# A change to a kernel

A Trainium2 kernel in raw Bass. Each change is traced through the code before it is run; then its result is given, and at the end why.

## The inputs

The reference program's inputs, by name, type and shape:

~~~text
x: float32 [16, 256, 256]
ctx_1024: float32 [16, 256, 256]
condB_tau: float32 [16]
fside_BxS2_0: float32 [16, 256]
L0_xcond_Wq: float32 [256, 256]
L0_xcond_bq: float32 [256]
L0_xcond_Wk: float32 [256, 256]
L0_xcond_bk: float32 [256]
L0_xcond_Wv: float32 [256, 256]
L0_xcond_bv: float32 [256]
L0_xcond_Wo: float32 [256, 256]
L0_xcond_bo: float32 [256]
L0_ffn_proj_w: float32 [8, 256]
L0_ffn_proj_b: float32 [8]
L0_ffn_expert_bias: float32 [8]
L0_ffn_fc1_w: float32 [8, 512, 256]
L0_ffn_fc1_b: float32 [8, 512]
L0_ffn_fc2_w: float32 [8, 256, 512]
L0_ffn_fc2_b: float32 [8, 256]
L0_ffn_sh1_w: float32 [1024, 256]
L0_ffn_sh1_b: float32 [1024]
L0_ffn_sh2_w: float32 [256, 1024]
L0_ffn_sh2_b: float32 [256]
~~~

## The kernel

This version passes the check below. Parts that the changes do not touch are left out, as marked.

~~~python
from contextlib import ExitStack
import numpy as np
import concourse.bass as bass
from concourse import mybir
F32 = mybir.dt.float32
F32R = mybir.dt.float32r
BF16 = mybir.dt.bfloat16
U32 = mybir.dt.uint32
ALU = mybir.AluOpType
ACT = mybir.ActivationFunctionType
AX_X = mybir.AxisListType.X
P = 128
B, S, D, H = 16, 256, 256, 16
DK = D // H
EPS = 1e-5
TOK_TILES = S // P
DCH = D // P
NT = B * TOK_TILES
PAIRS = H // 2
HALF = P // 2
GROUP_H = P // DK
QUADS = H // 4
ROW_MAX = 3 * DK
ROW_DELTA = ROW_MAX + 2
STEPS = 11
# ... lines 26 to 35 left out
    for par in range(2):
# ... lines 37 to 39 left out
def live(b):
    return not isinstance(b, int) or 0 <= b < B
def pipeline(eng, body):
    for i in (-1, 0, 1):
        body(i, i % 2)
    with eng.Fori(1, B // 2 - 1) as n:
        body(2 * n, 0)
        body(2 * n + 1, 1)
    for i in range(B - 2, B + 2):
        body(i, i % 2)
def attention(nc, ctx0, dram, x_res, res_stats, common):
    with ExitStack() as ctx:
        def sb(name, shape, dt=F32):
            return ctx.enter_context(nc.sbuf_tensor(name, shape, dt))
        def psum(name, shape):
            return ctx.enter_context(nc.psum_tensor(name, shape, F32))
        def sem(name):
            return ctx0.enter_context(nc.semaphore(name))
# ... lines 58 to 60 left out
        WQ, WK, WV, WO = range(4)
# ... lines 62 to 66 left out
        b_qk = sb("b_qk", [P, 2, DCH])
# ... lines 68 to 76 left out
        xnT_hi = sb("xnT_hi", [P, DCH, S], F32R)
        xnT_lo = sb("xnT_lo", [P, DCH, S], F32R)
        ctx_raw = sb("ctx_raw", [P, 2, DCH, S])
        ctx_hi = sb("ctx_hi", [P, 2, DCH, S], F32R)
        ctx_lo = sb("ctx_lo", [P, 2, DCH, S], F32R)
        tau = sb("tau", [P, 2])
        tau_bq = sb("tau_bq", [P, 2, DCH])
        q_f = sb("q_f", [P, 2, S])
        k_f = sb("k_f", [P, 2, S])
        q_hi = sb("q_hi", [P, 2, S], F32R)
        q_lo = sb("q_lo", [P, 2, S], F32R)
        k_hi = sb("k_hi", [P, 2, S], F32R)
        k_lo = sb("k_lo", [P, 2, S], F32R)
# ... lines 90 to 101 left out
        bankA = [psum(f"bankA{n}", [P, 2, S]) for n in range(2)]
# ... lines 103 to 111 left out
        ctx_in = [sem("ctx_in0"), sem("ctx_in1")]
        delta_rows = [[sem(f"delta_rows{n}{half}") for half in range(2)] for n in range(2)]
        ctx_hi_ready = sem("ctx_hi_ready"); ctx_lo_ready = sem("ctx_lo_ready")
# ... lines 115 to 117 left out
        a_filled = sem("a_filled")
        xnT_hi_ready = sem("xnT_hi_ready"); xnT_lo_ready = sem("xnT_lo_ready")
        qk_ready = sem("qk_ready"); qk_hi_ready = sem("qk_hi_ready"); qk_lo_ready = sem("qk_lo_ready")
# ... lines 121 to 124 left out
        v_filled = sem("v_filled"); v_ready = sem("v_ready")
        s_filled = sem("s_filled"); exp_done = sem("exp_done")
        pv_done = sem("pv_done"); u_ready = sem("u_ready")
        d_filled = sem("d_filled"); d_free = sem("d_free"); recip_ready = sem("recip_ready")
        oT_hi_ready = sem("oT_hi_ready"); oT_lo_ready = sem("oT_lo_ready")
        x_res_ready = sem("x_res_ready")
        JOB_XNT, JOB_Q, JOB_K = 0, 1, 2
        JOBS = 3 + 2 * QUADS
        def job_qs(m):
            return 3 + 2 * m
        def job_ks(m):
            return 4 + 2 * m
        K_ON_DVE = 2
        def two_loads(b, par):
            return 16 * (b + 2 - par)
        block = ctx.enter_context(nc.Block())
        @block.sync
        def _(sp):
# ... lines 143 to 145 left out
            sp.dma_start(one_rows[:, :], dram["one_rows"]).then_inc(small_in, 16)
            sp.dma_start(b_qk[:, :, :], dram["b_qk"]).then_inc(small_in, 16)
            sp.dma_start(bv_row[:, :], dram["bv"].partition_broadcast(P)).then_inc(small_in, 16)
            sp.dma_start(bo_row[:, :], dram["bo"].partition_broadcast(P)).then_inc(small_in, 16)
            sp.dma_start(ctx_raw[:, 0], dram["ctxT"][0].rearrange("(c p) s -> p c s", p=P)).then_inc(ctx_in[0], 16)
            sp.dma_start(tau[:, 0:1], dram["tau"][0:1].partition_broadcast(P)).then_inc(ctx_in[0], 16)
            for n, w in enumerate(("WqT", "WkT", "WvT", "WoT")):
                sp.dma_start(w_raw[:, n], dram[w].rearrange("(c p) d -> p c d", p=P)).then_inc(w_in, 16)
# ... lines 154 to 160 left out
            def load_delta_rows(b, par, half):
                heads = slice(half * H // 2, (half + 1) * H // 2)
                for p in range(2):
                    at = p * HALF + ROW_DELTA
                    dst = k_st[par][at:at + 2, heads, :].rearrange("r (s p) k -> r p s k", p=2)[:, p]
                    src = dram["delta_hl"][bass.ds(b, 1)].rearrange("o r k -> (o r) k")
                    src = src[:, None, :].to_broadcast([2, PAIRS // 2, S])
                    sp.dma_start(dst.bitcast(F32), src).then_inc(delta_rows[par][half], 16)
            def iteration(i, par):
                a, nxt = i + 1, i + 2
                if live(nxt):
                    if live(nxt - 2):
                        sp.wait_ge(qk_lo_ready, 2 * (nxt - 1))
                    sp.dma_start(ctx_raw[:, par], dram["ctxT"][bass.ds(nxt, 1)].rearrange(
                        "o (c p) s -> p (o c) s", p=P)).then_inc(ctx_in[par], 16)
                    sp.dma_start(tau[:, par:par + 1], dram["tau"][bass.ds(nxt, 1)].partition_broadcast(P)).then_inc(ctx_in[par], 16)
                for half in range(2):
                    if live(a):
# ... lines 179 to 183 left out
                    if live(i):
                        sp.wait_ge(max_hi_ready, 2 * i + half + 1)
                        sp.wait_ge(max_lo_ready, 2 * i + half + 1)
                        for p in range(2):
                            for n, part in enumerate((max_hi[half], max_lo[half])):
                                at = p * HALF + ROW_MAX + n
                                sp.dma_start(q_st[par][at:at + 1, half * PAIRS // 2:(half + 1) * PAIRS // 2, :].bitcast(F32),
                                             part[p * PAIRS // 2:(p + 1) * PAIRS // 2, :].bitcast(F32)).then_inc(max_rows[half], 16)
            pipeline(sp, iteration)
        @block.gpsimd
        def _(pool):
# ... lines 195 to 198 left out
            def reciprocal_std(b):
                pool.wait_ge(ln_ready, b + 1)
                pool.tensor_tensor(rstd[:, 0], mean_var[:, :, 1], eps_exp[:, 0], ALU.add).then_inc(var_eps, 1)
                pool.wait_ge(var_eps, b + 1)
                pool.tensor_tensor(rstd[:, 1], rstd[:, 0], eps_exp[:, 1], ALU.pow).then_inc(rstd_ready, 1)
            def add_bo(b):
                pool.wait_ge(small_in, 5 * 16)
                pool.wait_ge(xn_ready, b + 1)
                xb = x_res[:, bass.ds(b * TOK_TILES, TOK_TILES), :]
                pool.tensor_tensor(xb, xb, bo_row[:, None, :].to_broadcast([P, TOK_TILES, D]), ALU.add).then_inc(bo_added, 1)
            def iteration(i, par):
                a = i + 1
                if isinstance(i, int) and i == -1:
                    reciprocal_std(0)
                    pool.wait_ge(w_split, 1)
                    pool.tensor_tensor(w_lo[:, :, :, :], w_raw[:, :, :, :], w_hi[:, :, :, :].bitcast(F32), ALU.subtract).then_inc(w_split, 1)
                    iteration_a(a, par)
                    pool.wait_ge(delta_split, 1)
                    pool.tensor_tensor(delta_hl[:, 1], delta[:, :], delta_hl[:, 0].bitcast(F32), ALU.subtract).then_inc(delta_split, 1)
                    pool.memset(k_st[1][:, :, :].bitcast(F32), 0.0).then_inc(k_clear[1], 1)
                    add_bo(0)
                    reciprocal_std(1)
                    pool.memset(v1[:, :, :, :], 0.0).then_inc(v_clear, 1)
                    pool.wait_ge(v_clear, 1)
                    pool.memset(v1[:, :, :, DK:DK + 1], 1.0).then_inc(v_clear, 1)
                    add_bo(1)
                    return
                if live(a):
                    iteration_a(a, par)
                if live(i + 2):
                    reciprocal_std(i + 2)
                    add_bo(i + 2)
            def iteration_a(a, par):
                pool.wait_ge(ctx_in[1 - par], two_loads(a, 1 - par))
                pool.wait_ge(small_in, 5 * 16)
                if live(a - 2):
                    pool.wait_ge(qk_ready, 2 * (a - 1))
                pool.tensor_tensor(tau_bq[:, 1 - par], b_qk[:, 0, :], tau[:, 1 - par:2 - par].to_broadcast([P, DCH]), ALU.mult).then_inc(tau_bq_ready, 1)
                pool.wait_ge(ctx_hi_ready, a + 1)
                pool.tensor_tensor(ctx_lo[:, 1 - par], ctx_raw[:, 1 - par], ctx_hi[:, 1 - par].bitcast(F32), ALU.subtract).then_inc(ctx_lo_ready, 1)
                for n, (f, hi, lo) in enumerate(((q_f, q_hi, q_lo), (k_f, k_hi, k_lo))):
                    pool.wait_ge(qk_hi_ready, 2 * a + n + 1)
                    pool.tensor_tensor(lo[:, :, :], f[:, :, :], hi[:, :, :].bitcast(F32), ALU.subtract).then_inc(qk_lo_ready, 1)
            pipeline(pool, iteration)
        @block.scalar
        def _(act):
            def iteration(i, par):
                a, sm, d = i + 1, i - 1, i - 2
                for t in range(STEPS):
                    if live(sm) and 2 <= t < 2 + PAIRS:
                        for h in (2 * (t - 2), 2 * (t - 2) + 1):
                            act.wait_ge(s_filled, H * sm + h + 1)
                            if h >= 8:
                                act.wait_ge(pv_done, QUADS * sm + (h - 8) // 4 + 1)
                            elif live(sm - 1):
                                act.wait_ge(pv_done, QUADS * (sm - 1) + (h + 8) // 4 + 1)
                            act.activation(probs[:, h % 8], bankS[h % 2][:, :, :], ACT.Exp, scale=float(DK) ** -0.5).then_inc(exp_done, 1)
                    if live(a):
                        if t == 0:
                            act.wait_ge(a_filled, JOBS * a + JOB_XNT + 1)
                            if live(a - 1):
                                act.wait_ge(a_filled, JOBS * (a - 1) + JOB_Q + 1)
                            act.activation(xnT_hi[:, :, :], bankA[0][:, :, :], ACT.Identity).then_inc(xnT_hi_ready, 1)
                        if t == 1:
                            act.wait_ge(a_filled, JOBS * a + JOB_Q + 1)
                            act.wait_ge(tau_bq_ready, a + 1)
                            if live(a - 1):
                                act.wait_ge(qk_lo_ready, 2 * (a - 1) + 1)
                            for g in range(2):
                                ins = act.activation(q_f[:, g], bankA[1][:, g], ACT.Identity, bias=tau_bq[:, 1 - par, g:g + 1], scale=tau[:, 1 - par:2 - par])
                            ins.then_inc(qk_ready, 1)
                        if t == 2:
                            act.wait_ge(a_filled, JOBS * a + JOB_K + 1)
                            if live(a - 1):
                                act.wait_ge(qk_lo_ready, 2 * (a - 1) + 2)
                            for g in range(2):
                                ins = act.activation(k_f[:, g], bankA[0][:, g], ACT.Identity, bias=b_qk[:, 1, g:g + 1])
                            ins.then_inc(qk_ready, 1)
                        if t >= 4 and t % 2 == 0:
                            m = (t - 4) // 2
                            act.wait_ge(a_filled, JOBS * a + job_qs(m) + 1)
                            if live(a - 2):
                                act.wait_ge(s_filled, H * (a - 2) + 4 * (m + 1))
                            act.activation(q_st[1 - par][:, 2 * m:2 * m + 2], bankA[job_qs(m) % 2][:, :, :], ACT.Identity, bias=one_rows[:, 0:1]).then_inc(q_st_ready, 1)
                            if m >= K_ON_DVE:
                                act.wait_ge(a_filled, JOBS * a + job_ks(m) + 1)
                                if not live(a - 2):
                                    act.wait_ge(k_clear[1 - par], 1)
                                for p in range(2):
                                    rows = slice(p * HALF, p * HALF + ROW_DELTA)
                                    ins = act.activation(k_st[1 - par][rows, 4 * m:4 * m + 4].rearrange("r (s p) k -> r p s k", p=2)[:, p],
                                                         bankA[job_ks(m) % 2][rows], ACT.Identity, bias=one_rows[rows, 1:2])
                                ins.then_inc(k_st_act, 1)
                    if live(d) and t == 5:
                        act.wait_ge(d_filled, 4 * d + 3)
                        if live(d - 1):
                            act.wait_ge(d_filled, 4 * (d - 1) + 4)
                        act.activation(oT_hi[:, :, :].rearrange("p c s -> p (c s)"), bankD[:, :], ACT.Identity).then_inc(oT_hi_ready, 1)
                    if live(sm) and t in (6, 10):
                        half = (t - 6) // 4
                        act.wait_ge(pv_done, QUADS * sm + 2 * half + 2)
                        if live(sm - 1):
                            act.wait_ge(d_filled, 4 * (sm - 1) + 2)
                        act.activation(u[:, 2 * half:2 * half + 2], bankV[:, :, :], ACT.Identity).then_inc(u_ready, 1)
                    if live(i) and t in (6, 9):
                        half = t // 9
                        act.wait_ge(maxT_filled, 2 * i + half + 1)
                        if live(i - 1):
                            act.wait_ge(max_rows[half], 64 * i)
                        act.activation(max_hi[half][:, :], bankD[0:H // 2, 0:S], ACT.Identity, scale=-1.0).then_inc(max_hi_ready, 1)
            act.wait_ge(small_in, 5 * 16)
            pipeline(act, iteration)
        @block.vector
        def _(dve):
# ... lines 313 to 316 left out
            def statistics(b):
                for c in range(TOK_TILES):
                    ins = dve.bn_stats(stats[:, c], x_res[:, bass.ds(b * TOK_TILES + c, 1), :].rearrange("p o d -> p (o d)"))
                ins.then_inc(stats_ready, 1)
            def mean_variance(b):
                for c in range(TOK_TILES):
                    ins = dve.bn_aggr(mean_var[:, c], stats[:, c])
                ins.then_inc(ln_ready, 1)
            def normalise(b):
                dve.wait_ge(rstd_ready, b + 1)
                if live(b - 1):
                    dve.wait_ge(a_filled, JOBS * (b - 1) + JOB_XNT + 1)
                for c in range(TOK_TILES):
                    ins = dve.tensor_scalar(xn[:, c], x_res[:, bass.ds(b * TOK_TILES + c, 1), :].rearrange("p o d -> p (o d)"),
                                            mean_var[:, c, 0:1], rstd[:, 1, c:c + 1], ALU.subtract, ALU.mult)
                ins.then_inc(xn_ready, 1)
            def iteration(i, par):
                a, d = i + 1, i - 2
                if isinstance(i, int) and i == -1:
                    dve.wait_ge(x_in[0], 16)
                    statistics(0)
                    dve.wait_ge(stats_ready, 1)
                    mean_variance(0)
                    normalise(0)
                for t in range(STEPS):
                    if live(a):
                        if t == 0:
                            dve.wait_ge(ctx_in[1 - par], two_loads(a, 1 - par))
                            if live(a - 2):
                                dve.wait_ge(v_filled, a - 1)
                            dve.tensor_copy(ctx_hi[:, 1 - par], ctx_raw[:, 1 - par]).then_inc(ctx_hi_ready, 1)
                            dve.wait_ge(xnT_hi_ready, a + 1)
                            dve.tensor_tensor(xnT_lo[:, :, :], bankA[0][:, :, :], xnT_hi[:, :, :].bitcast(F32), ALU.subtract).then_inc(xnT_lo_ready, 1)
                        if t in (2, 3):
                            n = t - 2
                            f, hi = ((q_f, q_hi), (k_f, k_hi))[n]
                            dve.wait_ge(qk_ready, 2 * a + n + 1)
                            if live(a - 1):
                                dve.wait_ge(a_filled, JOBS * a)
                            dve.tensor_copy(hi[:, :, :], f[:, :, :]).then_inc(qk_hi_ready, 1)
                        if t == 3 and isinstance(i, int) and i == -1:
                            dve.wait_ge(sel_in, 16)
                            dve.tensor_copy(sel[:, :, :, :], sel_raw).then_inc(sel_ready, 1)
                        if t >= 4 and t % 2 == 0 and (t - 4) // 2 < K_ON_DVE:
                            m = (t - 4) // 2
                            dve.wait_ge(a_filled, JOBS * a + job_ks(m) + 1)
                            if live(a - 2):
                                dve.wait_ge(s_filled, H * (a - 2) + 4 * (m + 1))
# ... lines 365 to 371 left out
                    if live(i) and t < PAIRS:
# ... lines 373 to 376 left out
                        for c in range(TOK_TILES):
                            dve.wait_ge(m_filled, 2 * PAIRS * i + 2 * t + c + 1)
                            dve.tensor_reduce(row_max[:, c, t // (PAIRS // 2), :, t % (PAIRS // 2)], bankM[c][:, :, :], AX_X, ALU.max).then_inc(m_free[c], 1)
                    if live(i + 2):
                        if t == 5:
# ... lines 382 to 398 left out
                    if live(d) and t == 5:
                        dve.wait_ge(oT_hi_ready, d + 1)
                        dve.tensor_tensor(oT_lo[:, :, :].rearrange("p c s -> p (c s)"), bankD[:, :],
                                          oT_hi[:, :, :].rearrange("p c s -> p (c s)").bitcast(F32), ALU.subtract).then_inc(d_free, 1)
                    if live(d) and t == 7:
                        dve.wait_ge(d_filled, 4 * d + 4)
# ... lines 405 to 412 left out
                    if live(i) and t in (6, 9):
# ... lines 414 to 416 left out
                            dve.wait_ge(max_rows[half], 64 * i)
                        dve.scalar_tensor_tensor(out=max_lo[half][:, :], in0=bankD[0:H // 2, 0:S], scalar=-1.0,
                                                 in1=max_hi[half][:, :].bitcast(F32), op0=ALU.mult, op1=ALU.subtract).then_inc(max_lo_ready, 1)
                    if live(i) and t == 10:
                        dve.wait_ge(v_filled, i + 1)
                        if live(i - 1):
                            dve.wait_ge(pv_done, QUADS * i)
                        else:
                            dve.wait_ge(v_clear, 2)
# ... lines 426 to 430 left out
        def _(pe):
            def three(out, terms):
                n = len(terms) * 3
                k = 0
                for (lh, ll), (rh, rl) in terms:
                    for lhs, rhs in ((lh, rh), (lh, rl), (ll, rh)):
                        ins = pe.matmul(out, lhs, rhs, start=(k == 0), stop=(k == n - 1))
                        k += 1
                return ins
            def project(bank, w, hi, lo):
                for g in range(DCH):
                    cols = slice(g * P, (g + 1) * P)
                    ins = three(bank[:, g], [((w_hi[:, w, c, cols], w_lo[:, w, c, cols]), (hi[:, c], lo[:, c])) for c in range(DCH)])
                return ins
            def stack(bank, m, which, hi, lo):
                for s in range(2):
                    pair = 2 * m + s
                    g, local = pair // (PAIRS // 2), pair % (PAIRS // 2)
                    pe.matmul(bank[:, s], sel[:, 2 * which, local], hi[:, g], start=True, stop=False)
                    ins = pe.matmul(bank[:, s], sel[:, 2 * which + 1, local], lo[:, g], start=False, stop=True)
                return ins
            def turn_maxima(i, half):
                for c in range(TOK_TILES):
                    pe.wait_ge(m_free[c], PAIRS * i + (half + 1) * PAIRS // 2)
                if live(i - 2):
                    pe.wait_ge(d_free, 4 * (i - 2) + 3 + half)
                if half == 1:
                    pe.wait_ge(max_lo_ready, 2 * i + 1)
                elif live(i - 1):
                    pe.wait_ge(max_lo_ready, 2 * i)
                for c in range(TOK_TILES):
                    ins = pe.transpose(bankD[0:H // 2, c * P:(c + 1) * P], row_max[:, c, half].rearrange("p a b -> p (a b)"), ident[:, :])
                ins.then_inc(maxT_filled, 1)
            def iteration(i, par):
                a, sm, d = i + 1, i - 1, i - 2
                for t in range(STEPS):
# ... lines 467 to 477 left out
                    if live(a):
                        if t == 0:
                            pe.wait_ge(xn_ready, a + 1)
                            if live(a - 1):
                                pe.wait_ge(k_st_act, 2 * a)
                            for c in range(DCH):
                                for tt in range(TOK_TILES):
                                    ins = pe.transpose(bankA[0][:, c, tt * P:(tt + 1) * P], xn[:, tt, c * P:(c + 1) * P], ident[:, :])
                            ins.then_inc(a_filled, 1)
                        if t == 1:
                            pe.wait_ge(xnT_lo_ready, a + 1)
                            pe.wait_ge(w_split, 2)
                            if live(a - 1):
                                pe.wait_ge(q_st_ready, QUADS * a)
                            project(bankA[1], WQ, xnT_hi, xnT_lo).then_inc(a_filled, 1)
                        if t == 2:
                            pe.wait_ge(ctx_hi_ready, a + 1)
                            pe.wait_ge(ctx_lo_ready, a + 1)
                            project(bankA[0], WK, ctx_hi[:, 1 - par], ctx_lo[:, 1 - par]).then_inc(a_filled, 1)
                        if t >= 4 and t % 2 == 0:
                            m = (t - 4) // 2
                            if m == 0:
                                pe.wait_ge(qk_lo_ready, 2 * a + 1)
                                pe.wait_ge(qk_ready, 2 * a + 1)
                                pe.wait_ge(sel_ready, 1)
                            else:
                                pe.wait_ge(q_st_ready, QUADS * a + m)
                            stack(bankA[1], m, 0, q_hi, q_lo).then_inc(a_filled, 1)
                            if m == 0:
                                pe.wait_ge(qk_lo_ready, 2 * a + 2)
                                pe.wait_ge(qk_ready, 2 * a + 2)
                            elif m <= K_ON_DVE:
                                pe.wait_ge(k_st_dve, K_ON_DVE * a + m)
                            else:
                                pe.wait_ge(k_st_act, (QUADS - K_ON_DVE) * a + m - K_ON_DVE)
                            stack(bankA[0], m, 1, k_hi, k_lo).then_inc(a_filled, 1)
                    if live(i) and t < PAIRS:
                        if t % 2 == 0:
                            m = t // 2
                            pe.wait_ge(q_st_ready, QUADS * i + m + 1)
                            if m < K_ON_DVE:
                                pe.wait_ge(k_st_dve, K_ON_DVE * i + m + 1)
                            else:
                                pe.wait_ge(k_st_act, (QUADS - K_ON_DVE) * i + m - K_ON_DVE + 1)
                        if t % 4 == 0:
                            pe.wait_ge(delta_rows[par][t // 4], two_loads(i, par))
                        for c in range(TOK_TILES):
                            if t > 0:
                                pe.wait_ge(m_free[c], PAIRS * i + t)
                            elif live(i - 1):
                                pe.wait_ge((m_free[0], v_ready)[c], (PAIRS * i, i)[c])
                            for p in range(2):
                                ins = pe.matmul(bankM[c][:, p], q_st[par][:, t, c * P:(c + 1) * P], k_st[par][:, 2 * t + p], start=True, stop=True)
# ... lines 531 to 574 left out
                        ins.then_inc(pv_done, 1)
                    if live(i) and t == 9:
                        turn_maxima(i, 1)
                    if live(i) and t == 10:
                        for c in range(TOK_TILES):
                            cols = slice(c * P, (c + 1) * P)
                            ins = three(bankM[1][:, c], [((ctx_hi[:, par, g, cols], ctx_lo[:, par, g, cols]), (w_hi[:, WV, g], w_lo[:, WV, g])) for g in range(DCH)])
                        ins.then_inc(v_filled, 1)
            pe.wait_ge(small_in, 5 * 16)
            pipeline(pe, iteration)
E_N, EH, SH = 8, 512, 1024
CAP = 1280
N_TOK = B * S
SUPER = 4
NS = NT // SUPER
ROW = D + 4
COL_W0, COL_W1, COL_TOK, COL_E0 = D, D + 1, D + 2, D + 3
BITS = 30
BITS_STEP = 2
CANDS = (1 << BITS_STEP) - 1
STEP_INCS = 4 + CANDS
SEARCH_STEPS = 16
FAR = 1 << 14
HALF_SEARCH = [10 + 3 * r for r in range(SEARCH_STEPS)]
HALF_SUMS = (58, 62, 66)
SLOT_TURN = 36
def route_consts():
    p = np.arange(P)
    tri = (p[:, None] < p[None, :]).astype(np.float32)
    experts = np.zeros((P, 3, E_N), np.float32)
    experts[:, 0] = np.arange(E_N)
    experts[:, 1] = E_N - np.arange(E_N)
    experts[:, 2] = CAP * np.arange(E_N)
    token = (np.arange(NT)[None, :] * P + p[:, None] + 1).astype(np.float32)
    return tri, experts, token
def super_live(s):
    return not isinstance(s, int) or 0 <= s < NS
def super_tiles(eng, body):
    body(0, 0)
    body(1, 1)
    with eng.Fori(1, NS // 2 - 1) as k:
        body(2 * k, 0)
        body(2 * k + 1, 1)
    for s in range(NS - 2, NS + 2):
        body(s, s % 2)
def route_and_shared(nc, ctx0, dram, x_res, stats, common):
    with ExitStack() as ctx:
        def sb(name, shape, dt=F32):
            return ctx.enter_context(nc.sbuf_tensor(name, shape, dt))
        def psum(name, shape, dt=F32):
            return ctx.enter_context(nc.psum_tensor(name, shape, dt))
        def sem(name):
            return ctx0.enter_context(nc.semaphore(name))
# ... lines 628 to 630 left out
        JC = SH // P
# ... lines 632 to 649 left out
        HB = 4
# ... lines 651 to 687 left out
        def piece(t, c):
            return t[:, :, :].rearrange("p a b -> p (a b)")[:, c * SH:(c + 1) * SH]
        def stage(n):
            at = n % 2 * SH
            return scratch[:, at:at + SH]
# ... lines 693 to 706 left out
            def write_out(s):
                sp.wait_ge(acc_free, s + 1)
                sp.sem_inc(sp_past, 1)
                sp.dma_start(ov[:, bass.ds(s * SUPER, SUPER), :], x_res[:, bass.ds(s * SUPER, SUPER), :]).then_inc(out_sem, 16)
# ... lines 711 to 720 left out
        def _(pool):
# ... lines 722 to 733 left out
            def low_weights(pair):
                for n in (2 * pair, 2 * pair + 1):
                    hi, lo, name, c = pieces[n]
                    pool.wait_ge(w_high, n + 1)
                    pool.tensor_tensor(piece(lo, c), stage(n), piece(hi, c).bitcast(F32), ALU.subtract).then_inc(w_done, 1)
            def add_b2(start, end):
                with pool.Fori(start, end) as s:
                    pool.wait_ge(xs_ready, s + 1)
                    xb = x_res[:, bass.ds(s * SUPER, SUPER), :]
                    pool.tensor_tensor(xb, xb, b2_row[:, None, :].to_broadcast([P, SUPER, D]), ALU.add).then_inc(b2_added, 1)
# ... lines 744 to 747 left out
            with pool.Fori(0, SLOT_TURN // HB) as r:
                for b in range(HB):
                    pool.wait_ge(h_act, HB * r + b + 1)
                    pool.tensor_tensor(h_parts[:, b, 1], h_f[:, b % 2], h_parts[:, b, 0].bitcast(F32), ALU.subtract).then_inc(h_ready, 1)
            pool.wait_ge(rows_copied, NS)
            pool.wait_ge(rows_ready, 1)
# ... lines 754 to 761 left out
        def _(act):
            def iteration(s, n):
                if super_live(s):
                    for half in range(2):
                        act.wait_ge(t_filled, 2 * s + half + 1)
                        act.sem_inc(act_past, 1)
                        act.activation(xT_hi[:, :, bass.ds(s * SUPER * P + half * 2 * P, 2 * P)], bank_t[half][:, :, :], ACT.Identity).then_inc(xT_hi_ready, 1)
                if super_live(s - 1):
                    act.wait_ge(z_filled, s)
                    if super_live(s - 2):
                        act.wait_ge(zr_filled, s - 1)
                    act.activation(z_turn[:, :], bank_z[:, :], ACT.Identity).then_inc(z_copied, 1)
                if super_live(s):
                    act.wait_ge(xs_ready, s + 1)
                    act.sem_inc(act_past, 1)
                    act.activation(rows[:, bass.ds(s * SUPER, SUPER), 0:D], xs[n][:, :, :], ACT.Identity).then_inc(rows_copied, 1)
                if isinstance(s, int) and s in (0, NS - 2):
                    for m in ((0, 1) if s == 0 else (2, 3)):
                        hi, lo, name, c = pieces[m]
                        act.wait_ge(w_staged[m % 2], 16 * (m // 2 + 1))
                        act.activation(piece(hi, c), stage(m), ACT.Identity).then_inc(w_high, 1)
            super_tiles(act, iteration)
            act.wait_ge(sig_in, 1)
            act.activation(z[:, :, :], z[:, :, :], ACT.Sigmoid).then_inc(sig_done, 1)
            def hidden(s):
                for j in range(JC):
                    g = s * JC + j
                    act.wait_ge(h_filled, g + 1)
                    if not (isinstance(s, int) and g < 2):
                        act.wait_ge(h_ready, g - 1)
                    if not (isinstance(s, int) and g < HB):
                        act.wait_ge(y_done, g - HB + 1)
                    bank = bank_h[j % 2][:, :, :].rearrange("p a b -> p (a b)")
                    act.activation(h_parts[:, j % HB, 0], bank, ACT.Gelu, bias=b1[:, j:j + 1])
                    act.activation(h_f[:, j % 2], bank, ACT.Gelu, bias=b1[:, j:j + 1]).then_inc(h_act, 1)
# ... lines 797 to 802 left out
            def link(ins):
                links[0] += 1
                ins.then_inc(chain, 1)
                dve.wait_ge(chain, links[0])
# ... lines 807 to 819 left out
            def layernorm(s, n):
                if super_live(s - 2):
                    dve.wait_ge(t_filled, 2 * (s - 1))
                    dve.wait_ge(rows_copied, s - 1)
                for j in range(SUPER):
                    t = s * SUPER + j
                    ins = dve.tensor_scalar(xs[n][:, j], x_res[:, bass.ds(t, 1), :].rearrange("p o d -> p (o d)"),
                                            mu[:, bass.ds(t, 1)], rstd[:, bass.ds(t, 1)], ALU.subtract, ALU.mult)
                ins.then_inc(xs_ready, 1)
# ... lines 829 to 848 left out
            def drain(s):
                dve.wait_ge(y_done, (s + 1) * JC)
                for m in range(SUPER // 2):
                    t = s * SUPER + 2 * m
                    ins = dve.tensor_tensor(x_res[:, t:t + 2], acc[s % 2][m][:, :, :], x_res[:, t:t + 2], ALU.add)
                ins.then_inc(acc_free, 1)
            def over_experts(t):
                return t[:, :, :].rearrange("p e t -> p t e")
            def each_token(t):
                return t[:, None, :].to_broadcast([P, E_N, NT])
            def each_expert(t):
                return t[:, :, None].to_broadcast([P, E_N, NT])
# ... lines 861 to 924 left out
            def before(mark, n):
                dve.tensor_copy(marks[:, :, :], mark[:, :, :]).then_inc(marked, 1)
                dve.wait_ge(summed, n + 1)
                for e in range(E_N):
                    ins = dve.tensor_tensor_scan(prob[:, e], ones[:, 0:NT], bank_z[:, e * NT:(e + 1) * NT], 0.0, ALU.mult, ALU.add)
                link(ins)
                totals = bank_z[:, 0:E_N * NT].rearrange("p (e t) -> p e t", e=E_N)
                inner = bank_r[:, :, :].rearrange("p a b -> p (a b)")[:, 0:E_N * NT].rearrange("p (e t) -> p e t", e=E_N)
                link(dve.tensor_tensor(g0[:, :, :], prob[:, :, :], totals, ALU.subtract))
                link(dve.tensor_tensor(g0[:, :, :], g0[:, :, :], inner, ALU.add))
# ... lines 935 to 958 left out
            def three(out, terms, start=True, stop=True):
                n, k = len(terms) * 3, 0
                for (lh, ll), (rh, rl) in terms:
                    for lhs, rhs in ((lh, rh), (lh, rl), (ll, rh)):
                        ins = pe.matmul(out, lhs, rhs, start=start and k == 0, stop=stop and k == n - 1)
                        k += 1
                return ins
# ... lines 966 to 991 left out
            def up(g):
                s, j = g // JC, g % JC
                if g >= 2:
                    pe.wait_ge(h_act, g - 1)
                at = slice(s * SUPER * P, (s + 1) * SUPER * P)
                three(bank_h[j % 2][:, :, :].rearrange("p a b -> p (a b)"),
                      [((w1_hi[:, c, j * P:(j + 1) * P], w1_lo[:, c, j * P:(j + 1) * P]), (xT_hi[:, c, at], xT_lo[:, c, at])) for c in range(DCH)]).then_inc(h_filled, 1)
            def down(g):
                s, j = g // JC, g % JC
                pe.wait_ge(h_ready, g + 1)
                if j == 0 and s >= 2:
                    pe.wait_ge(acc_free, s - 1)
                for tt in range(SUPER):
                    cols = slice(tt * P, (tt + 1) * P)
                    for q, (part, w2) in enumerate(((0, w2_hi), (0, w2_lo), (1, w2_hi))):
                        ins = pe.matmul(acc[s % 2][tt // 2][:, tt % 2], h_parts[:, g % HB, part, cols], w2[:, j], start=(j == 0 and q == 0 and tt % 2 == 0),
                                        stop=(j == JC - 1 and q == 2), skip_group_check=True)
                ins.then_inc(y_done, 1)
# ... lines 1010 to 1028 left out
def run_experts(nc, ctx0, dram, common):
    JC = EH // P
    BATCHES = [(0, 4), (4, 4), (8, 2)]
    CH = len(BATCHES)
    BODY = 2 * CH
    BODIES = E_N // 2
    with ExitStack() as ctx:
        def sb(name, shape, dt=F32):
            return ctx.enter_context(nc.sbuf_tensor(name, shape, dt))
        def psum(name, shape):
            return ctx.enter_context(nc.psum_tensor(name, shape, F32))
        def sem(name):
            return ctx0.enter_context(nc.semaphore(name))
# ... lines 1042 to 1072 left out
        def chunks_before(k, m, p):
            return CH * k + sum(1 for q in range(m) if q % 2 == p)
        def tiles_through(k, m):
            if m < 0:
                k, m = k - 1, m + BODY
            per_body = sum(BATCHES[q % CH][1] for q in range(m % 2, BODY, 2))
            return per_body * k + sum(BATCHES[q % CH][1] for q in range(m % 2, m + 1, 2))
        def bodies(eng, body):
            body(0)
            with eng.Fori(1, BODIES - 1) as k:
                body(k)
            body(BODIES - 1)
        def ring(m, j):
            return (JC * m + j) % 3
        def precedes(k, m):
            if m:
                return k, m - 1
            return None if isinstance(k, int) and k == 0 else (k - 1, BODY - 1)
        def follows(k, m, ahead):
            if m + ahead < BODY:
                return k, m + ahead
            if isinstance(k, int) and k == BODIES - 1:
                return None
            return k + 1, m + ahead - BODY
# ... lines 1097 to 1099 left out
            def load_weights(e, n):
                if not (isinstance(e, int) and e == 0):
                    sp.dma_start(w_raw[:, :, :], dram["fcT"][bass.ds(e, 1)].rearrange("o p a b -> p (o a) b")).then_inc(w_in, 16)
                sp.dma_start(b2_row[n][:, :], dram["fc2_b"][bass.ds(e, 1)].rearrange("o d -> (o d)").partition_broadcast(P)).then_inc(b2_in[n], 16)
                sp.dma_start(b1[n][:, :], dram["fc1_b"][bass.ds(e, 1)].rearrange("o p j -> p (o j)")).then_inc(b1_in[n], 16)
            def load_chunk(k, m):
                e = 2 * k + m // CH
                first, tiles = BATCHES[m % CH]
                src = dram["slots"].rearrange("(e t p) r -> p (e t) r", e=E_N, p=P)[:, bass.ds(e * (CAP // P) + first, tiles)]
                sp.dma_start(xe[m % 2][:, 0:tiles], src).then_inc(xe_in[m % 2], 16)
# ... lines 1110 to 1133 left out
            def low_weights(e, n):
                pool.wait_ge(w_high, e + 1)
                pool.tensor_tensor(w_lo[n][:, :, :], w_raw[:, :, :], w_hi[n][:, :, :].bitcast(F32), ALU.subtract).then_inc(w_ready, 1)
# ... lines 1137 to 1156 left out
            def high(k, m):
                n = BODY * k + m
                tiles = BATCHES[m % CH][1]
                act.wait_ge(t_filled, n + 1)
                if not (isinstance(n, int) and n < 2):
                    act.wait_ge(h_filled, JC * (n - 1))
                for half in range(tiles // 2):
                    ins = act.activation(xeT_hi[m % 2][:, :, half * 2 * P:(half + 1) * 2 * P], bank_t[half][:, :, :], ACT.Identity)
                ins.then_inc(t_high, 1)
# ... lines 1166 to 1181 left out
        def _(dve):
            def high_weights(e, n):
                dve.wait_ge(w_in, 16 * (e + 1))
                dve.tensor_copy(w_hi[n][:, :, :], w_raw[:, :, :]).then_inc(w_high, 1)
            def low(k, m):
                n = BODY * k + m
                tiles = BATCHES[m % CH][1]
                dve.wait_ge(t_high, n + 1)
                for half in range(tiles // 2):
                    at = slice(half * 2 * P, (half + 1) * 2 * P)
                    ins = dve.tensor_tensor(xeT_lo[m % 2][:, :, at], bank_t[half][:, :, :], xeT_hi[m % 2][:, :, at].bitcast(F32), ALU.subtract)
                ins.then_inc(t_ready, 1)
            def slot_values(k, m):
# ... lines 1195 to 1198 left out
                PICKS = 4
# ... lines 1200 to 1260 left out
            def three(out, terms, start=True, stop=True):
                n, k = len(terms) * 3, 0
                for (lh, ll), (rh, rl) in terms:
                    for lhs, rhs in ((lh, rh), (lh, rl), (ll, rh)):
                        ins = pe.matmul(out, lhs, rhs, start=start and k == 0, stop=stop and k == n - 1)
                        k += 1
                return ins
            def turn(k, m):
                tiles = BATCHES[m % CH][1]
                pe.wait_ge(xe_in[m % 2], 16 * (chunks_before(k, m, m % 2) + 1))
                for half in range(tiles // 2):
                    for c in range(DCH):
                        for j in range(2):
                            ins = pe.transpose(bank_t[half][:, c, j * P:(j + 1) * P], xe[m % 2][:, 2 * half + j, c * P:(c + 1) * P], ident[:, :])
                ins.then_inc(t_filled, 1)
# ... lines 1276 to 1305 left out
            def body(k):
                for m in range(BODY):
                    for j in range(JC):
                        up(k, m, j)
                        if j == 1 and follows(k, m, 1):
                            turn(*follows(k, m, 1))
                        if j >= 2:
                            down(k, m, j - 2)
                        elif precedes(k, m):
                            down(*precedes(k, m), JC + j - 2)
# ... lines 1316 to 1318 left out
def moe_block(nc, dram):
    with ExitStack() as ctx:
        def sb(name, shape, dt=F32):
            return ctx.enter_context(nc.sbuf_tensor(name, shape, dt))
# ... lines 1323 to 1326 left out
        common = {
# ... lines 1328 to 1332 left out
            "fc_in": ctx.enter_context(nc.semaphore("fc_in")),
            "xe0_in": ctx.enter_context(nc.semaphore("xe0_in")),
            "x_out": ctx.enter_context(nc.semaphore("x_out")),
# ... lines 1336 to 1339 left out
def kernel(**inputs):
# ... lines 1341 to 1346 left out
    def columns(w, chunks):
        return w.reshape(w.shape[0], chunks, P).transpose(2, 1, 0)
# ... lines 1349 to 1372 left out
    for name, a in arrays.items():
        a = np.ascontiguousarray(a)
        given[f"in_{name}_dram"] = a
        dram[name] = nc.dram_tensor(f"in_{name}_dram", a.shape, mybir.dt.from_np(a.dtype), kind="ExternalInput").ap()
    dram["delta_hl"] = nc.dram_tensor("delta_hl_dram", (B, 2, S), F32, kind="Internal").ap()
    dram["slots"] = nc.dram_tensor("slots_dram", (E_N * CAP, ROW), F32, kind="Internal").ap()
    dram["out"] = nc.dram_tensor("out_dram", (B, S, D), F32, kind="ExternalOutput").ap()
# ... lines 1380 to 1383 left out
~~~

## The check

Each version is built for the chip and then run in the instruction-level simulator with its race detector on. The run must end, and the outputs must be finite and agree with the reference within bounds. A version can fail by a data race, a semaphore race, a deadlock, NaN or inf, wrong values, a read of memory that it has not written, or a refusal by the build. The simulator fills memory that was never written with NaN and refuses most reads of bytes that still belong to an earlier tile.

## Change 1, to the kernel above

~~~diff
--- before.py
+++ after.py
@@ -128,13 +128,13 @@
         d_filled = sem("d_filled"); d_free = sem("d_free"); recip_ready = sem("recip_ready")
         oT_hi_ready = sem("oT_hi_ready"); oT_lo_ready = sem("oT_lo_ready")
         x_res_ready = sem("x_res_ready")
-        JOB_XNT, JOB_Q, JOB_K = 0, 1, 2
+        JOB_XNT, JOB_K, JOB_Q = 0, 1, 2
         JOBS = 3 + 2 * QUADS
         def job_qs(m):
             return 3 + 2 * m
         def job_ks(m):
             return 4 + 2 * m
-        K_ON_DVE = 2
+        K_ON_DVE = 1
         def two_loads(b, par):
             return 16 * (b + 2 - par)
         block = ctx.enter_context(nc.Block())
@@ -201,6 +201,9 @@
                 pool.tensor_tensor(rstd[:, 0], mean_var[:, :, 1], eps_exp[:, 0], ALU.add).then_inc(var_eps, 1)
                 pool.wait_ge(var_eps, b + 1)
                 pool.tensor_tensor(rstd[:, 1], rstd[:, 0], eps_exp[:, 1], ALU.pow).then_inc(rstd_ready, 1)
+            def low_context(b, par):
+                pool.wait_ge(ctx_hi_ready, b + 1)
+                pool.tensor_tensor(ctx_lo[:, par], ctx_raw[:, par], ctx_hi[:, par].bitcast(F32), ALU.subtract).then_inc(ctx_lo_ready, 1)
             def add_bo(b):
                 pool.wait_ge(small_in, 5 * 16)
                 pool.wait_ge(xn_ready, b + 1)
@@ -212,6 +215,7 @@
                     reciprocal_std(0)
                     pool.wait_ge(w_split, 1)
                     pool.tensor_tensor(w_lo[:, :, :, :], w_raw[:, :, :, :], w_hi[:, :, :, :].bitcast(F32), ALU.subtract).then_inc(w_split, 1)
+                    low_context(0, 0)
                     iteration_a(a, par)
                     pool.wait_ge(delta_split, 1)
                     pool.tensor_tensor(delta_hl[:, 1], delta[:, :], delta_hl[:, 0].bitcast(F32), ALU.subtract).then_inc(delta_split, 1)
@@ -222,21 +226,21 @@
                     pool.wait_ge(v_clear, 1)
                     pool.memset(v1[:, :, :, DK:DK + 1], 1.0).then_inc(v_clear, 1)
                     add_bo(1)
+                    low_context(1, 1)
                     return
                 if live(a):
                     iteration_a(a, par)
                 if live(i + 2):
                     reciprocal_std(i + 2)
                     add_bo(i + 2)
+                    low_context(i + 2, par)
             def iteration_a(a, par):
                 pool.wait_ge(ctx_in[1 - par], two_loads(a, 1 - par))
                 pool.wait_ge(small_in, 5 * 16)
                 if live(a - 2):
                     pool.wait_ge(qk_ready, 2 * (a - 1))
                 pool.tensor_tensor(tau_bq[:, 1 - par], b_qk[:, 0, :], tau[:, 1 - par:2 - par].to_broadcast([P, DCH]), ALU.mult).then_inc(tau_bq_ready, 1)
-                pool.wait_ge(ctx_hi_ready, a + 1)
-                pool.tensor_tensor(ctx_lo[:, 1 - par], ctx_raw[:, 1 - par], ctx_hi[:, 1 - par].bitcast(F32), ALU.subtract).then_inc(ctx_lo_ready, 1)
-                for n, (f, hi, lo) in enumerate(((q_f, q_hi, q_lo), (k_f, k_hi, k_lo))):
+                for n, (f, hi, lo) in enumerate(((k_f, k_hi, k_lo), (q_f, q_hi, q_lo))):
                     pool.wait_ge(qk_hi_ready, 2 * a + n + 1)
                     pool.tensor_tensor(lo[:, :, :], f[:, :, :], hi[:, :, :].bitcast(F32), ALU.subtract).then_inc(qk_lo_ready, 1)
             pipeline(pool, iteration)
@@ -259,18 +263,18 @@
                             if live(a - 1):
                                 act.wait_ge(a_filled, JOBS * (a - 1) + JOB_Q + 1)
                             act.activation(xnT_hi[:, :, :], bankA[0][:, :, :], ACT.Identity).then_inc(xnT_hi_ready, 1)
-                        if t == 1:
+                        if t == 2:
                             act.wait_ge(a_filled, JOBS * a + JOB_Q + 1)
                             act.wait_ge(tau_bq_ready, a + 1)
                             if live(a - 1):
-                                act.wait_ge(qk_lo_ready, 2 * (a - 1) + 1)
+                                act.wait_ge(qk_lo_ready, 2 * (a - 1) + 2)
                             for g in range(2):
                                 ins = act.activation(q_f[:, g], bankA[1][:, g], ACT.Identity, bias=tau_bq[:, 1 - par, g:g + 1], scale=tau[:, 1 - par:2 - par])
                             ins.then_inc(qk_ready, 1)
-                        if t == 2:
+                        if t == 1:
                             act.wait_ge(a_filled, JOBS * a + JOB_K + 1)
                             if live(a - 1):
-                                act.wait_ge(qk_lo_ready, 2 * (a - 1) + 2)
+                                act.wait_ge(qk_lo_ready, 2 * (a - 1) + 1)
                             for g in range(2):
                                 ins = act.activation(k_f[:, g], bankA[0][:, g], ACT.Identity, bias=b_qk[:, 1, g:g + 1])
                             ins.then_inc(qk_ready, 1)
@@ -318,6 +322,11 @@
                 for c in range(TOK_TILES):
                     ins = dve.bn_stats(stats[:, c], x_res[:, bass.ds(b * TOK_TILES + c, 1), :].rearrange("p o d -> p (o d)"))
                 ins.then_inc(stats_ready, 1)
+            def high_context(b, par):
+                dve.wait_ge(ctx_in[par], two_loads(b, par))
+                if live(b - 2):
+                    dve.wait_ge(v_filled, b - 1)
+                dve.tensor_copy(ctx_hi[:, par], ctx_raw[:, par]).then_inc(ctx_hi_ready, 1)
             def mean_variance(b):
                 for c in range(TOK_TILES):
                     ins = dve.bn_aggr(mean_var[:, c], stats[:, c])
@@ -337,19 +346,16 @@
                     statistics(0)
                     dve.wait_ge(stats_ready, 1)
                     mean_variance(0)
+                    high_context(0, 0)
                     normalise(0)
                 for t in range(STEPS):
                     if live(a):
                         if t == 0:
-                            dve.wait_ge(ctx_in[1 - par], two_loads(a, 1 - par))
-                            if live(a - 2):
-                                dve.wait_ge(v_filled, a - 1)
-                            dve.tensor_copy(ctx_hi[:, 1 - par], ctx_raw[:, 1 - par]).then_inc(ctx_hi_ready, 1)
                             dve.wait_ge(xnT_hi_ready, a + 1)
                             dve.tensor_tensor(xnT_lo[:, :, :], bankA[0][:, :, :], xnT_hi[:, :, :].bitcast(F32), ALU.subtract).then_inc(xnT_lo_ready, 1)
                         if t in (2, 3):
                             n = t - 2
-                            f, hi = ((q_f, q_hi), (k_f, k_hi))[n]
+                            f, hi = ((k_f, k_hi), (q_f, q_hi))[n]
                             dve.wait_ge(qk_ready, 2 * a + n + 1)
                             if live(a - 1):
                                 dve.wait_ge(a_filled, JOBS * a)
@@ -417,6 +423,8 @@
                             dve.wait_ge(max_rows[half], 64 * i)
                         dve.scalar_tensor_tensor(out=max_lo[half][:, :], in0=bankD[0:H // 2, 0:S], scalar=-1.0,
                                                  in1=max_hi[half][:, :].bitcast(F32), op0=ALU.mult, op1=ALU.subtract).then_inc(max_lo_ready, 1)
+                    if live(i + 2) and t == 9:
+                        high_context(i + 2, par)
                     if live(i) and t == 10:
                         dve.wait_ge(v_filled, i + 1)
                         if live(i - 1):
@@ -479,36 +487,33 @@
                         if t == 0:
                             pe.wait_ge(xn_ready, a + 1)
                             if live(a - 1):
-                                pe.wait_ge(k_st_act, 2 * a)
+                                pe.wait_ge(k_st_act, (QUADS - K_ON_DVE) * a)
                             for c in range(DCH):
                                 for tt in range(TOK_TILES):
                                     ins = pe.transpose(bankA[0][:, c, tt * P:(tt + 1) * P], xn[:, tt, c * P:(c + 1) * P], ident[:, :])
                             ins.then_inc(a_filled, 1)
                         if t == 1:
-                            pe.wait_ge(xnT_lo_ready, a + 1)
                             pe.wait_ge(w_split, 2)
+                            pe.wait_ge(ctx_hi_ready, a + 1)
+                            pe.wait_ge(ctx_lo_ready, a + 1)
                             if live(a - 1):
                                 pe.wait_ge(q_st_ready, QUADS * a)
-                            project(bankA[1], WQ, xnT_hi, xnT_lo).then_inc(a_filled, 1)
+                            project(bankA[1], WK, ctx_hi[:, 1 - par], ctx_lo[:, 1 - par]).then_inc(a_filled, 1)
                         if t == 2:
-                            pe.wait_ge(ctx_hi_ready, a + 1)
-                            pe.wait_ge(ctx_lo_ready, a + 1)
-                            project(bankA[0], WK, ctx_hi[:, 1 - par], ctx_lo[:, 1 - par]).then_inc(a_filled, 1)
+                            pe.wait_ge(xnT_lo_ready, a + 1)
+                            project(bankA[0], WQ, xnT_hi, xnT_lo).then_inc(a_filled, 1)
                         if t >= 4 and t % 2 == 0:
                             m = (t - 4) // 2
                             if m == 0:
-                                pe.wait_ge(qk_lo_ready, 2 * a + 1)
-                                pe.wait_ge(qk_ready, 2 * a + 1)
+                                pe.wait_ge(qk_lo_ready, 2 * a + 2)
+                                pe.wait_ge(qk_ready, 2 * a + 2)
                                 pe.wait_ge(sel_ready, 1)
                             else:
                                 pe.wait_ge(q_st_ready, QUADS * a + m)
                             stack(bankA[1], m, 0, q_hi, q_lo).then_inc(a_filled, 1)
-                            if m == 0:
-                                pe.wait_ge(qk_lo_ready, 2 * a + 2)
-                                pe.wait_ge(qk_ready, 2 * a + 2)
-                            elif m <= K_ON_DVE:
+                            if 1 <= m <= K_ON_DVE:
                                 pe.wait_ge(k_st_dve, K_ON_DVE * a + m)
-                            else:
+                            elif m > K_ON_DVE:
                                 pe.wait_ge(k_st_act, (QUADS - K_ON_DVE) * a + m - K_ON_DVE)
                             stack(bankA[0], m, 1, k_hi, k_lo).then_inc(a_filled, 1)
                     if live(i) and t < PAIRS:
@@ -575,7 +580,8 @@
                         ins.then_inc(pv_done, 1)
                     if live(i) and t == 9:
                         turn_maxima(i, 1)
-                    if live(i) and t == 10:
+                    if live(i) and t == 8:
+                        pe.wait_ge(m_free[1], PAIRS * (i + 1))
                         for c in range(TOK_TILES):
                             cols = slice(c * P, (c + 1) * P)
                             ins = three(bankM[1][:, c], [((ctx_hi[:, par, g, cols], ctx_lo[:, par, g, cols]), (w_hi[:, WV, g], w_lo[:, WV, g])) for g in range(DCH)])
~~~

### Trace

1. Hunks in order.
- Constants: `JOB_XNT, JOB_K, JOB_Q = 0, 1, 2`; `K_ON_DVE` goes from 2 to 1.
- Pool: new `low_context` (`ctx_hi`, `ctx_raw`, `ctx_lo`, `ctx_lo_ready`), called for batches 0, 1 and `i + 2`; its two lines leave `iteration_a`; the lo loop now takes k, then q.
- ACT: q_f moves to t == 2, k_f to t == 1; their `qk_lo_ready` counts swap.
- DVE: new `high_context`, called before `normalise(0)` and at t == 9; the inline copy at t == 0 goes; the hi order becomes k, q.
- PE: `k_st_act` count in terms of `K_ON_DVE`; t == 1 projects K into `bankA[1]`, t == 2 projects Q into `bankA[0]`; stack waits redone; V projection at t == 8 with a wait on `m_free[1]`.

2. Job numbers. One a-trip on PE makes XNT (count 1, `bankA[0]`), K (count 2, `bankA[1]`), Q (count 3, `bankA[0]`), then qs(m) and ks(m). JOBS = 3 + 8 = 11. `job_qs(m)` is odd and `job_ks(m)` even, so qs is in `bankA[1]` and ks in `bankA[0]`; the stack calls agree with `bankA[job_qs(m) % 2]` and `bankA[job_ks(m) % 2]`.

3. Do the projection readers follow the new banks? PE now has `project(bankA[1], WK, ...)` and `project(bankA[0], WQ, xnT_hi, xnT_lo)`. The ACT lines that the diff leaves as context are `act.activation(q_f[:, g], bankA[1][:, g], ...)` and `act.activation(k_f[:, g], bankA[0][:, g], ...)`. Only the `t` tests and the lo counts moved. So k_f is taken from `bankA[0]`, where XNT was transposed and Q will be projected, and q_f is taken from `bankA[1]`, where K lies. The banks are crossed.

4. First trip, i = -1, a = 0. ACT at t == 0 waits for `a_filled` 1 and writes `xnT_hi`; DVE subtracts and sets `xnT_lo_ready` to 1. PE at t == 1 waits for `w_split` 2, `ctx_hi_ready` 1 and `ctx_lo_ready` 1, then writes K to `bankA[1]`; `a_filled` becomes 2. ACT at t == 1 waits `JOBS * 0 + JOB_K + 1` = 2 and reads `bankA[0]`. PE at t == 2 waits only `pe.wait_ge(xnT_lo_ready, a + 1)` and starts Q into `bankA[0]`.

5. Does anything order those two accesses? The Q projection follows the K projection in PE order and follows the DVE read of `bankA[0]`. The ACT read's increment is `qk_ready`, which PE first awaits at t == 4 (`qk_ready, 2 * a + 2`). The ACT read in turn waits for 2, not 3, so it is not after Q either. Neither direction is ordered: PE writes the bank while ACT reads it. `bankA[0]` is [P, 2, S] F32, 2 x 256 x 4 = 2048 bytes, one whole bank. The Trainium skill's PSUM page says TensorE writing and ScalarE reading one bank and quadrant together is a collision which the hardware does not arbitrate. All 128 partitions are touched by both.

6. Could values alone survive? No. Even if ACT won, k_f would be the transposed xn plus a bias, or a mix with Q; q_f would be tau * K + tau_bq. Scores would be wrong. This holds in every trip: at a = 8 the counts are 88 + 2 and 88 + 3 with the same crossed banks, and at a = 15 (i = 14) 165 + 2 and 165 + 3.

7. Could a hang come before this point? Pool at i = -1 runs `reciprocal_std(0)`, w_lo, then `low_context(0, 0)`, which waits `ctx_hi_ready` 1. DVE sets it in `high_context(0, 0)`, which needs `ctx_in[0]` at `two_loads(0, 0)` = 32: the two preamble loads on SP give it. `normalise(0)` follows and waits `rstd_ready` 1, already produced by Pool before `low_context`. `delta_split` and the weight-high split are in left-out lines. PE t == 0 needs `xn_ready` 1. No cycle shows among the printed lines.

8. Does the later context path hold? At i = -1, DVE t == 9 calls `high_context(1, 1)`, needing `ctx_in[1]` at 16 * (1 + 2 - 1) = 32; SP loads nxt = 1 in its i = -1 trip without a wait on lo. At i = 6: nxt = 8, SP waits `qk_lo_ready` 14, which is the lo work of batch 6 made in trip 5. That chain goes through K's projection, which waited `ctx_lo_ready` 7, so `ctx_raw[:, 0]` is no longer read. `high_context(8, 0)` waits `v_filled` 7, set by V of batch 6 at PE t == 8 of this trip, before DVE t == 9. The reads of `ctx_hi` and `ctx_lo` by K and V of batch 6 are over. Pool's `low_context` waits `ctx_hi_ready` 9, which comes after that wait. At i = 13 the last call is for batch 15; at 14 `live(16)` closes it.

9. Moved V projection. It writes `bankM[1]` after `m_free[1]` reaches `PAIRS * (i + 1)`: 8 at i = 0, 128 at i = 15. DVE makes eight increments per trip at t < PAIRS, none of them waiting on `v_filled`. The next trip's `bankM[1]` write waits `v_ready`, i. That reuse is closed.

10. `K_ON_DVE` 1. DVE handles m = 0 and ACT m = 1, 2, 3. PE waits `k_st_dve` a + 1 before ks(1), and `k_st_act` 3a + 1 and 3a + 2 before ks(2) and ks(3); then 3a before the next XNT. The score waits use the same formula. The DVE write of k_st is in left-out lines, so its body is not judged; the counts balance.

11. The lo and hi waits in their new order: ACT's k_f waits `qk_lo_ready` 2(a - 1) + 1, the k subtract, first in Pool's loop; q_f waits + 2. DVE takes k at `qk_ready` 2a + 1. These match the new order; `stack` m = 0 waits both.

12. Weighing. The crossed banks in steps 3 to 5 are met first, at a = 0, and lack any ordering on every schedule; the wrong values of step 6 are a consequence checked only at the end. Forecast: the race detector should stop the run on ACT's k_f read of `bankA[0]` against PE's Q projection into it.

Verdict before the run: it fails with a data race (chance of passing: 2 in 100).

### Result

The version failed with a data race.

~~~text
PsumBankConflict: PSUM bank conflict (core 0): Activation READ(bankA0) and the earlier PE WRITE(bankA0) both use PSUM bank 0, partitions 0-31, and nothing orders them: the earlier instruction is PE instruction #18 and engine Activation is only synchronized with PE instructions through #16.
Prior Instruction I-1921 :  PE Matmult out=[dt.float32@bankA0_set:[[512, 128], [1, 256]]] in=[dt.float32r@xnT_lo_set:[[512, 128], [1, 256]], dt.float32r@w_hi_set:[[2048, 128], [1, 128]]] start_tensor_calc=False stop_tensor_calc=False tile_size=(128, 128) tile_position=(0, 0) 
Current Instruction I-425 : ACT Activation wait:S[a_filled]>=2 out=[dt.float32@k_f_set:[[512, 128], [1, 256]]] in=[dt.float32@bankA0_set:[[512, 128], [1, 256]], dt.float32@b_qk_set+2:[[4, 128], [1, 1]], 1, 0] func=ActivationFunctionType.Identity 
~~~

## Trying a fix

Steps 3 to 5 found this. Activation I-425 writes `k_f` from bankA0 after `a_filled>=2`; PE I-1921, with `xnT_lo`, is the Q projection, count 3. PE reaches #18, ACT's ordering #16. Both evacuations must read PE's new banks; moving PE's outputs instead would need new reuse waits.

~~~diff
--- before.py
+++ after.py
@@ -270,5 +270,5 @@
                                 act.wait_ge(qk_lo_ready, 2 * (a - 1) + 2)
                             for g in range(2):
-                                ins = act.activation(q_f[:, g], bankA[1][:, g], ACT.Identity, bias=tau_bq[:, 1 - par, g:g + 1], scale=tau[:, 1 - par:2 - par])
+                                ins = act.activation(q_f[:, g], bankA[0][:, g], ACT.Identity, bias=tau_bq[:, 1 - par, g:g + 1], scale=tau[:, 1 - par:2 - par])
                             ins.then_inc(qk_ready, 1)
                         if t == 1:
@@ -277,5 +277,5 @@
                                 act.wait_ge(qk_lo_ready, 2 * (a - 1) + 1)
                             for g in range(2):
-                                ins = act.activation(k_f[:, g], bankA[0][:, g], ACT.Identity, bias=b_qk[:, 1, g:g + 1])
+                                ins = act.activation(k_f[:, g], bankA[1][:, g], ACT.Identity, bias=b_qk[:, 1, g:g + 1])
                             ins.then_inc(qk_ready, 1)
                         if t >= 4 and t % 2 == 0:
~~~

K at count 2 is now read from `bankA[1]`, Q at count 3 from `bankA[0]`. PE overwrites both only after `qk_ready` 2a + 2, and Q follows the XNT reads through `xnT_lo_ready`. No count or allocation changes. The remaining risk is a fault hidden until now by the early stop, in the moved context work, the V projection or a left-out use of `K_ON_DVE`; the printed waits balance, so passing is likely. Chance of passing: 88 in 100.

The patched version passed the check.

The pass confirms that reading K from `bankA[1]` and Q from `bankA[0]` removes the reported conflict and leaves no fault that the check meets; the patched version was not run on a chip. The patch cures the fault: it adds no wait and gives up neither an overlap nor a part of the change. The printed lines show no other place with crossed banks. The pass also bears out the forecast on the risks it named.

## Why change 1 failed

A count on `a_filled` orders a reader after the job it counts, so the reader has to use that job's bank, and the next job into that bank has to wait for the read. Before the change, PE wrote Q to `bankA[1]` and K to `bankA[0]`, as the ACT lines read them, and the stack jobs waited for `qk_ready` before reusing either bank.

A run on a chip would give wrong values. The Trainium skill's PSUM page says hardware does not arbitrate a TensorE write against a ScalarE read in one bank and quadrant. Without overlap, k_f would still not hold K, by the code.

The trace in hindsight. The forecast was right. Step 3 (the crossed banks), step 4 (the wait for 2) and step 5 (no order between the read and the Q projection) decided it, and all three hold.

Step 7 leaned on left-out lines for `delta_split` and the weight-high split, and step 10 for the DVE write of `k_st`. The patched version passes with the moved context work, the V projection at t == 8 and `K_ON_DVE` = 1 in place, though no run tested one of them alone.

To carry over. When a change alters which bank or buffer a job writes, as by swapping the order of jobs that alternate between two PSUM banks, check each reader's bank against the bank its producer now writes, along with the semaphore counts.
